# A change to a kernel

A Trainium2 kernel in Tile. Each change is traced through the code before it is run; then its result is given, and at the end why.

## The inputs

The reference program's inputs, by name, type and shape:

~~~text
x: float32 [64, 32, 256]
itok_B_1_198: int32 [64]
itok_B_0_7: int32 [64]
itok_B_0_6: int32 [64]
itok_B_0_15: int32 [64]
L0_cond_weights: float32 [200, 32, 32]
L0_attn_Wq: float32 [2048, 256]
L0_attn_Wk: float32 [2048, 256]
L0_attn_Wv: float32 [2048, 256]
L0_attn_Wg: float32 [2048, 256]
L0_attn_Wo: float32 [256, 2048]
L0_attn_Ws1: float32 [16, 256]
L0_attn_Ws2: float32 [1024, 16]
L0_attn_bs2: float32 [1024]
L0_attn_g_norm_weight: float32 [128]
L0_cond2_Wg: float32 [256, 1024]
L0_cond2_Wu: float32 [256, 1024]
L0_cond2_Wd: float32 [1024, 256]
L0_cond2_Ag: float32 [8, 256, 16]
L0_cond2_Bg: float32 [8, 16, 1024]
L0_cond2_Au: float32 [8, 256, 16]
L0_cond2_Bu: float32 [8, 16, 1024]
L0_cond2_Ad: float32 [8, 1024, 16]
L0_cond2_Bd: float32 [8, 16, 256]
L0_ffn_w1: float32 [682, 256]
L0_ffn_w3: float32 [682, 256]
L0_ffn_w2: float32 [256, 682]
L1_cond_W: float32 [256, 256]
L1_cond_A: float32 [8, 16, 256]
L1_cond_Bm: float32 [8, 256, 16]
L1_cond_scalings: float32 [8]
L1_attn_W_qkv: float32 [256, 768]
L1_attn_b_qkv: float32 [768]
L1_attn_W_dense: float32 [256, 256]
L1_attn_b_dense: float32 [256]
L1_cond2_W: float32 [16, 256, 256]
L1_cond2_b: float32 [16, 256]
L1_ffn_w_gate_up: float32 [1408, 256]
L1_ffn_w_down: float32 [256, 704]
~~~

## The kernel

This version passes the check below. Parts that the changes do not touch are left out, as marked.

~~~python
from contextlib import ExitStack
import numpy as np
import concourse.bass as bass
import concourse.tile as tile
from concourse import mybir
from concourse._compat import with_exitstack
F32 = mybir.dt.float32
I32 = mybir.dt.int32
AF = mybir.ActivationFunctionType
ALU = mybir.AluOpType
AX = mybir.AxisListType
P = 128
B = 64
T = 32
D = 256
NG = 16
ROUND = 12582912.0
_CONST = {}
_NCONST = 0
for _name, _n in (
    ("ident", 128), ("pair", 64), ("cos", 32), ("sin", 32), ("cos4", 4),
    ("sin4", 4), ("causal", 32), ("blk4", 4), ("blk8", 8), ("quad", 4), ("own8", 8), ("odd", 2), ("p_mod32", 1), ("p", 1), ("p_mod16", 1),
# ... lines 23 to 26 left out
_IDX = {"cond_tok": (0, 16), "lora": (16, 80), "lora2": (80, 144), "expert": (144, 208), "expert_tok": (208, 224)}
_NIDX = 224
# ... lines 29 to 32 left out
    def put(name, a):
        lo, hi = _CONST[name]
        c[:, lo:hi] = np.asarray(a, f).reshape(P, hi - lo)
    same = p[:, None] // T == p[None, :] // T
# ... lines 37 to 73 left out
):
    nc = tc.nc
    MULT, ADD, SUB, MAX, MIN = ALU.mult, ALU.add, ALU.subtract, ALU.max, ALU.min
    ctx.enter_context(tc.manual_schedule())
    keep = ctx.enter_context(tc.tile_pool(name="keep", bufs=1))
    psum = ctx.enter_context(tc.tile_pool(name="psum", bufs=8, space=bass.MemoryType.PSUM))
    def bank():
        return psum.tile([P, 512], F32, tag="ps", name="ps")
    ct = keep.tile([P, _NCONST], F32, tag="ct", name="ct")
    it = keep.tile([P, _NIDX], I32, tag="it", name="it")
    nc.sync.dma_start(out=it[:, :16], in_=idxs[:, :16])
    nc.scalar.dma_start(out=ct, in_=consts)
    def const(name):
        lo, hi = _CONST[name]
        return ct[:, lo:hi]
    ident = const("ident")
    xq = [keep.tile([P, 2, D], F32, tag=f"x{q}", name=f"x{q}") for q in range(8)]
    def load_x(first, last):
        for q in range(first, last):
            nc.sync.dma_start(
                out=xq[q], in_=x_in[q * 256 : (q + 1) * 256, :].rearrange("(g p) f -> p g f", p=P)
            )
    load_x(0, 2)
    xg = [xq[g // 2][:, g % 2, :] for g in range(NG)]
    itf = keep.tile([P, _NIDX], F32, tag="itf", name="itf")
    def idx(name, of=itf):
        lo, hi = _IDX[name]
        return of[:, lo:hi]
    cidx = keep.tile([P, NG], I32, tag="cidx", name="cidx")
    nc.vector.tensor_copy(idx("cond_tok"), idx("cond_tok", it))
    nc.vector.tensor_scalar(cidx, idx("cond_tok"), 32.0, const("p_mod32"), MULT, ADD)
    scal = keep.tile([P, 1], F32, tag="scal", name="scal")
    gnwt = keep.tile([P, 1], F32, tag="gnwt", name="gnwt")
    ones = keep.tile([P, P], F32, tag="ones", name="ones")
    mhalf = keep.tile([P, 8], F32, tag="mhalf", name="mhalf")
    eidx = keep.tile([P, B], I32, tag="eidx", name="eidx")
    aidx = keep.tile([P, B], I32, tag="aidx", name="aidx")
    bidx = keep.tile([P, 32], I32, tag="bidx", name="bidx")
    bidf = keep.tile([P, 32], F32, tag="bidf", name="bidf")
    didx = keep.tile([P, 8], I32, tag="didx", name="didx")
    didf = keep.tile([P, 8], F32, tag="didf", name="didf")
    lidx = keep.tile([P, 8], I32, tag="lidx", name="lidx")
    lidf = keep.tile([P, 8], F32, tag="lidf", name="lidf")
    fold = keep.tile([P, P], F32, tag="fold", name="fold")
    def small_tables():
# ... lines 119 to 127 left out
        of_pair = keep.tile([P, 32, 2], F32, tag="m6", name="of_pair")
# ... lines 129 to 134 left out
        own = keep.tile([P, 8, 8], F32, tag="m6", name="own")
# ... lines 136 to 142 left out
        of_chunk = keep.tile([P, 8, 8], F32, tag="m6", name="of_chunk")
# ... lines 144 to 149 left out
    slots = ctx.enter_context(tc.tile_pool(name="slots", bufs=10))
    def slot(name, shape):
        return slots.tile(shape, F32, tag="slot", name=name)
    kept = ctx.enter_context(tc.tile_pool(name="kept", bufs=1))
    f1 = kept.tile([P, 2, 768], F32, tag="f1", name="f1")
    f3 = kept.tile([P, 2, 768], F32, tag="f3", name="f3")
    f2w = kept.tile([P, 6, D], F32, tag="f2w", name="f2w")
    f13 = kept.tile([P, 2, P], F32, tag="f13", name="f13")
    guT = kept.tile([P, 2, 1408], F32, tag="guT", name="guT")
    dnT = kept.tile([P, 6, D], F32, tag="dnT", name="dnT")
    def largest(s, r, v):
        nc.vector.tensor_reduce(s, v, AX.X, MAX, apply_absolute_value=True)
        nc.vector.tensor_scalar(s, s, 1.0 / 127.0, 1e-8, MULT, MAX)
        nc.vector.reciprocal(r, s)
    def rounded(v, s, r):
        nc.vector.tensor_scalar(v, v, r, ROUND, MULT, ADD)
        nc.vector.tensor_scalar(v, v, ROUND, 127.0, SUB, MIN)
        nc.vector.tensor_scalar(v, v, -127.0, s, MAX, MULT)
    def prepare(pool):
        for t, src in ((f1, f1T), (f3, f3T), (f2w, f2T)):
            nc.scalar.dma_start(out=t, in_=src.rearrange("(c p) f -> p c f", p=P))
        nc.gpsimd.memset(dnT[:64, 5, :], 0.0)
        rows = [(wgu[k * P : (k + 1) * P, :], D) for k in range(11)]
        rows += [(wdown[k * P : (k + 1) * P, :], 704) for k in range(2)]
        tiles = {}
        def load_row(k):
            if k < len(rows):
                src, n = rows[k]
                t = pool.tile([P, n], F32, tag=f"row{n}", name=f"row{n}", bufs=2 if n == D else 1)
                nc.scalar.dma_start(out=t, in_=src)
                tiles[k] = t
        for t in (f1, f3, f2w):
            flat = t.rearrange("p c f -> p (c f)")
            part = pool.tile([P, 1], F32, tag="part", name="part")
# ... lines 184 to 188 left out
            s = pool.tile([P, 1], F32, tag="tsc", name="tsc")
            nc.vector.tensor_scalar(s, ps[:, :1], 1.0 / (682 * 256), None, MULT)
            r = pool.tile([P, 1], F32, tag="trc", name="trc")
# ... lines 192 to 203 left out
        for k, (_, n) in enumerate(rows):
            t = tiles.pop(k)
            s = pool.tile([P, 1], F32, tag="qs", name="qs")
            r = pool.tile([P, 1], F32, tag="qr", name="qr")
# ... lines 208 to 228 left out
            if k != 10:
                load_row(k + 2 if k < 10 else k + 1)
    def load(to, src):
        nc.sync.dma_start(out=to, in_=src)
        return to
    mlp = {}
    def load_mlp(part):
        if part == 0:
            for i in range(2):
                mlp["ag", i] = slot(f"ag{i}", [P, 1024])
            mlp["la"] = mlp["ag", 0][:, 768:].rearrange("p (j c i) -> p j c i", j=4, c=2)
            mlp["lbt"] = mlp["ag", 1][:, 768:]
        names = {0: (("cgt", 0), ("cut", 0), ("bx", 0)), 1: (("bx", 1), ("cgt", 1)), 2: (("cut", 1), ("cdt", 0))}
        for key in names.get(part, (("cdt", 1),)):
            name, i = key
            if name == "bx":
                mlp[key] = slot(f"bx{i}", [P, 1024])
                continue
            if name == "cdt":
                mlp[key] = load(
                    slot(f"cdt{i}", [P, 4, D]), cd[i * 512 : (i + 1) * 512, :].rearrange("(c p) f -> p c f", p=P)
                )
            else:
                src = cg if name == "cgt" else cu
                mlp[key] = load(
                    slot(f"{name}{i}", [P, 2, 512]),
                    src[:, i * 512 : (i + 1) * 512].rearrange("(p c) f -> p c f", c=2),
                )
    dram = ctx.enter_context(tc.tile_pool(name="dram", bufs=1, space=bass.MemoryType.DRAM))
    alora = dram.tile([8 * P, 192], F32, tag="alora", name="alora")
    blora = dram.tile([4 * P, 4 * P], F32, tag="blora", name="blora")
    alin = dram.tile([8 * P, 32], F32, tag="alin", name="alin")
    blin = dram.tile([P, D], F32, tag="blin", name="blin")
    own_in = dram.tile([8 * P, D], F32, tag="own_in", name="own_in")
    own_out = dram.tile([8 * P, D], F32, tag="own_out", name="own_out")
    def staged():
        return first.tile([P, D], F32, tag="sg", name="staged", bufs=2)
# ... lines 266 to 283 left out
    def tabulate():
        def ways_in(table, src, lo, rows):
            to = table.rearrange("(a p) v -> p a v", p=P)
            with nc.allow_non_contiguous_dma(reason="ranks of an adapter"):
                nc.sync.dma_start(
                    out=to[:, :, lo : lo + 16], in_=src[rows, :].rearrange("p (a i) -> p a i", i=16)
                )
        def every_other(k):
            return slice(k, D, 2)
# ... lines 293 to 299 left out
        yield
        for i, src in enumerate((ag, au)):
            for k in range(2):
                ways_in(alora, src, k * 32 + i * 16, every_other(k))
            yield
        for k in range(8):
            ways_in(alora, ad, 64 + k * 16, slice(k * P, (k + 1) * P))
            if k % 2:
                yield
        for half in range(2):
            for i, src in enumerate((bg, bu)):
                rows = slice((2 * half + i) * P, (2 * half + i + 1) * P)
                nc.sync.dma_start(
                    out=blora[rows, :].rearrange("p (k f) -> p k f", k=4),
                    in_=src.rearrange("p (k half f) -> p half k f", k=4, half=2)[:, half, :, :],
                )
                yield
    first = ctx.enter_context(tc.tile_pool(name="first", bufs=1))
    chunks = [{} for _ in range(8)]
    def two(ap):
        return ap.rearrange("p (g f) -> p g f", g=2)
    def turned(of, name, pool, bufs=None, groups=(0, 1), to=None):
        ps = bank()
        for gi in groups:
            for c in range(2):
                nc.tensor.transpose(
                    ps[:, c * 256 + gi * P : c * 256 + (gi + 1) * P], of(gi, c), ident
                )
        t = pool.tile([P, 2, 256], F32, tag=name, name=name, bufs=bufs) if to is None else to
        cols = slice(groups[0] * P, (groups[-1] + 1) * P)
        nc.scalar.copy(t[:, :, cols], ps.rearrange("p (c t) -> p c t", c=2)[:, :, cols])
        return t
    def of_batch(m, ch):
        return m[:, ch * 8 : ch * 8 + 8].unsqueeze(2).to_broadcast([P, 8, T])
    def by_batch(ap):
        return ap.rearrange("p (b t) -> p b t", t=T)
    def tokens_in(ch):
        c = chunks[ch]
        third = ch % 3 == 2
        c["xT"] = turned(
            lambda gi, k: xq[ch][:, gi, :].rearrange("p (i two) -> p two i", two=2)[:, k, :],
            "xT3" if third else "xT", w if third else first, 1 if third else 2,
        )
    def tokens_back(ch):
        ps = bank()
        for gi in range(2):
            for k in range(2):
                nc.tensor.transpose(
                    ps[:, gi * 256 + k * P : gi * 256 + (k + 1) * P],
                    chunks[ch]["xT"][:, k, gi * P : (gi + 1) * P], ident,
                )
        nc.scalar.copy(
            xq[ch].rearrange("p g (i two) -> p g two i", two=2), ps.rearrange("p (g two i) -> p g two i", g=2, two=2)
        )
    def gather(to, table, at, held):
        if held:
            row = first.tile([P, 1], I32, tag="at", name="at", bufs=16)
            nc.vector.tensor_copy(row, at)
            at = row
        nc.gpsimd.indirect_dma_start(
            out=to, out_offset=None, in_=table, in_offset=bass.IndirectOffsetOnAxis(ap=at, axis=0)
        )
    def way_in(b):
        return mlp["ag", b // 4][:, b % 4 * 192 : (b % 4 + 1) * 192]
    def fetch_in(ch, b, held=True):
        gather(way_in(b), alora, aidx[:, ch * 8 + b : ch * 8 + b + 1], held)
    def way_out(j):
        return mlp["bx", j // 2][:, j % 2 * 512 : (j % 2 + 1) * 512]
    def fetch_out(ch, j, held=True):
        gather(way_out(j), blora, bidx[:, ch * 4 + j : ch * 4 + j + 1], held)
    def fetch_down(ch, held=True):
        gather(bdt, bd, didx[:, ch : ch + 1], held)
    def fetch_linear(ch):
        rows = slice(ch * P, (ch + 1) * P)
        load(mlp["la"].rearrange("p j c i -> p (j c i)"), own_in[rows, :])
        load(mlp["lbt"], own_out[rows, :])
    def adapters_in(ch):
# ... lines 377 to 387 left out
        c["u1"] = u1 = first.tile([P, 2, 4, T], F32, tag="sg", name="u1", bufs=2)
# ... lines 389 to 392 left out
    def adapters_spread(ch):
# ... lines 394 to 398 left out
        u = first.tile([P, 2, 256], F32, tag="u", name="u")
# ... lines 400 to 404 left out
        c["hT"] = first.tile([P, 8, 256], F32, tag="hT", name="hT")
    def gate_up(ch, k):
        c = chunks[ch]
        part = slice(k % 4 * P, (k % 4 + 1) * P)
        ps = bank()
        c["gu", k] = ps
        for i, name in enumerate(("cgt", "cut")):
            for j in range(2):
                nc.tensor.matmul(
                    ps[:, i * 256 : (i + 1) * 256], lhsT=mlp[name, k // 4][:, j, part],
                    rhs=c["xT"][:, j, :], start=(i == 0 and j == 0), stop=False,
                )
    def gate_up_adapters(ch, g):
# ... lines 418 to 429 left out
        for b, ps in enumerate(banks):
            sg = first.tile([P, 256], F32, tag="sg", name="sg", bufs=2)
            nc.scalar.activation(sg, ps[:, :256], AF.Silu)
            nc.vector.tensor_tensor(c["hT"][:, 4 * g + b, :], ps[:, 256:], sg, MULT)
    def pair_down(ch):
        for gi in range(2):
            nc.scalar.copy(
                adp[:, :, :, gi, :],
                mlp["ag", gi][:, :768].rearrange("p (r v) -> p r v", r=4)[:, :, 64:].rearrange(
                    "p r (k i) -> p r k i", k=8
                ),
            )
# ... lines 442 to 456 left out
    def down(ch):
# ... lines 458 to 470 left out
        yT = big.tile([P, 2, 256], F32, tag="yT", name="yT")
        nc.scalar.copy(yT.rearrange("p c t -> p (c t)"), ps)
        c["yT"] = yT
        c["gT"] = first.tile([P, 8, 256], F32, tag="hT", name="gT")
        nc.vector.memset(c["gT"][64:, 5, :], 0.0)
    def ffn_up(ch, k):
# ... lines 477 to 479 left out
        sg = first.tile([P, 256], F32, tag="sg", name="sg", bufs=2)
# ... lines 481 to 496 left out
    def ffn_down(ch):
        c = chunks[ch]
        ps = bank()
        for k in range(6):
            for i in range(2):
                nc.tensor.matmul(
                    ps[:, i * 256 : (i + 1) * 256], lhsT=f2w[:, k, i::2], rhs=c["gT"][:, k, :],
                    start=(k == 0 and i == 0), stop=(k == 5 and i == 1),
                )
        x = c["xT"].rearrange("p c t -> p (c t)")
        nc.vector.tensor_tensor(x, ps, x, ADD)
    def linear_adapters(ch):
# ... lines 509 to 511 left out
            for j in range(4):
                nc.tensor.matmul(
                    ps[32 * j : 32 * j + 32, :64], lhsT=mlp["la"][:, j, k, :],
                    rhs=c["xT"][:, k, j * 64 : (j + 1) * 64], start=(k == 0), stop=(k == 1),
                )
        xa = big.tile([P, 2, 2, T], F32, tag="xa", name="xa")
        nc.vector.tensor_tensor(
            xa, ps[:, :64].rearrange("p (b t) -> p b t", b=2).unsqueeze(1).to_broadcast([P, 2, 2, T]),
            const("quad").rearrange("p (a b) -> p a b", a=2).unsqueeze(3).to_broadcast([P, 2, 2, T]), MULT,
        )
        c["xa"] = xa
    def linear(ch):
        c = chunks[ch]
        banks = [bank(), bank()]
        for gi in range(2):
            for i in range(2):
                for k in range(2):
                    nc.tensor.matmul(
                        banks[gi][:, i * P : (i + 1) * P], lhsT=lw[:, k, i * P : (i + 1) * P],
                        rhs=c["xT"][:, k, gi * P : (gi + 1) * P], start=(i == 0 and k == 0), stop=False,
                    )
        for i in range(2):
            for gi in range(2):
                rows = slice(64 * gi, 64 * gi + 64)
                nc.tensor.matmul(
                    banks[gi][:, i * P : (i + 1) * P], lhsT=mlp["lbt"][rows, i * P : (i + 1) * P],
                    rhs=c["xa"][rows, :, :, :].rearrange("p a b t -> p (a b t)"), start=False, stop=(i == 1),
                )
        eT = big.tile([P, 2, 256], F32, tag="eT", name="eT", bufs=2)
        for gi in range(2):
            nc.scalar.copy(
                eT[:, :, gi * P : (gi + 1) * P], banks[gi][:, :256].rearrange("p (c t) -> p c t", c=2)
            )
        c["eT"] = eT
    with ExitStack() as s1:
        p1 = s1.enter_context(tc.tile_pool(name="p1", bufs=1))
        work = s1.enter_context(tc.tile_pool(name="work", bufs=2))
        preparing = prepare(s1.enter_context(tc.tile_pool(name="rows", bufs=2)))
        weights = {}
        def load_weights(hq, names=("wq", "wk", "wv", "wg", "wo")):
            got = weights.setdefault(hq, [])
            for name, src in (("wq", wqT), ("wk", wkT), ("wv", wvT), ("wg", wgT)):
                if name not in names:
                    continue
                t = slot(name, [P, 2, 512])
                cols = slice(hq * 512, (hq + 1) * 512)
                if name in ("wv", "wg"):
                    nc.sync.dma_start(out=t, in_=src[:, cols].rearrange("(c p) f -> p c f", p=P))
                else:
                    for c in range(2):
                        halves = src[c * P : (c + 1) * P, cols].rearrange(
                            "p (h half r) -> p half h r", h=4, half=2
                        )
                        for half in range(2):
                            nc.sync.dma_start(
                                out=t[:, c, half * 256 : (half + 1) * 256].rearrange(
                                    "p (h r) -> p h r", h=4
                                ),
                                in_=halves[:, half, :, :],
                            )
                got.append(t)
            if "wo" in names:
                t = slot("wo", [P, 4, D])
                nc.sync.dma_start(
                    out=t, in_=woT[hq * 512 : (hq + 1) * 512, :].rearrange("(h p) m -> p h m", p=P)
                )
                got.append(t)
        def scale_wo(hq):
            t = weights[hq][4]
            nc.vector.tensor_scalar(t, t, gnwt, None, MULT)
        ws1c = p1.tile([P, 2, 16], F32, tag="ws1c", name="ws1c")
        nc.scalar.dma_start(out=ws1c, in_=ws1T.rearrange("(c p) r -> p c r", p=P))
        for name, src, queue in (("wq", wqT, nc.sync), ("wk", wkT, nc.scalar)):
            t, to = slot(f"{name}p", [P, 2, 512]), slot(name, [P, 2, 512])
            queue.dma_start(out=t, in_=src[:, :512].rearrange("(c p) f -> p c f", p=P))
            weights.setdefault(0, []).append(to)
            for c in range(2):
                nc.scalar.copy(
                    to[:, c, :].rearrange("p (half h r) -> p half h r", half=2, h=4),
                    t[:, c, :].rearrange("p (h half r) -> p half h r", h=4, half=2),
                )
        ws2 = p1.tile([P, 1024], F32, tag="ws2", name="ws2")
        for i in range(4):
            nc.sync.dma_start(out=ws2[32 * i : 32 * i + 17, :], in_=ws2T)
        load_x(2, 6)
        load_weights(0, ("wv", "wg"))
        load_x(6, 8)
        nc.sync.dma_start(out=it[:, 16:], in_=idxs[:, 16:])
        nc.sync.dma_start(out=gnwt, in_=gnw)
        load_weights(0, ("wo",))
        nc.sync.dma_start(out=scal, in_=lscal)
        load_weights(1)
        ws1 = p1.tile([P, 2, 4, 32], F32, tag="ws1", name="ws1")
        nc.vector.memset(ws1, 0.0)
        cwt = p1.tile([P, NG, T], F32, tag="cwt", name="cwt")
        def gather_cond(q):
            for g in range(q * 4, q * 4 + 4):
                nc.gpsimd.indirect_dma_start(
                    out=cwt[:, g, :], out_offset=None, in_=condw,
                    in_offset=bass.IndirectOffsetOnAxis(ap=cidx[:, g : g + 1], axis=0),
                )
        hsT = [p1.tile([P, 2, 512], F32, tag=f"hsT{q}", name=f"hsT{q}") for q in range(4)]
        own = first.tile([P, NG, 4, T], F32, tag="hT", name="own")
        def own_weights(lo, hi):
            shape = [P, hi - lo, 4, T]
            nc.vector.tensor_tensor(
                own[:, lo:hi, :, :], cwt[:, lo:hi, :].unsqueeze(2).to_broadcast(shape),
                const("blk4").unsqueeze(1).unsqueeze(3).to_broadcast(shape), MULT,
            )
        def condition(q, halves=(0, 1)):
            banks = [bank(), bank()]
            for gi in range(halves[0] * 2, halves[-1] * 2 + 2):
                g = q * 4 + gi
                for c in range(2):
                    nc.tensor.matmul(
                        banks[c][:, gi * P : (gi + 1) * P],
                        lhsT=xg[g][:, c * P : (c + 1) * P],
                        rhs=own[:, g, :, :].rearrange("p a b -> p (a b)"),
                        start=True, stop=True,
                    )
            cols = slice(halves[0] * 256, halves[-1] * 256 + 256)
            for c in range(2):
                nc.scalar.copy(hsT[q][:, c, cols], banks[c][:, cols])
        rT = [p1.tile([P, 512], F32, tag=f"rT{q}", name=f"rT{q}") for q in range(4)]
        def low_rank(q, halves=(0, 1)):
            cols = slice(halves[0] * 256, halves[-1] * 256 + 256)
            ps = bank()
            for c in range(2):
                nc.tensor.matmul(
                    ps[:, cols], lhsT=ws1[:, c, :, :].rearrange("p i r -> p (i r)"), rhs=hsT[q][:, c, cols],
                    start=(c == 0), stop=(c == 1),
                )
            nc.scalar.activation(rT[q][:, cols], ps[:, cols], AF.Identity, bias=const("row16"))
        for q in range(4):
            gather_cond(q)
        nc.gpsimd.memset(mhalf, -0.5)
        nc.gpsimd.memset(ones, 1.0)
        for i in range(4):
            nc.vector.tensor_copy(ws1[:, :, i, :16], ws1c)
        own_weights(0, 1)
        own_weights(1, 2)
        condition(0, (0,))
        low_rank(0, (0,))
        own_weights(2, 4)
        cosb = const("cos").unsqueeze(1).to_broadcast([P, 16, T])
        sinb = const("sin").unsqueeze(1).to_broadcast([P, 16, T])
        steps = [(hq, q) for hq in range(4) for q in range(8)]
        state = [{} for _ in steps]
        def at(i):
            hq, q = steps[i]
            return hq, q, weights[hq], hsT[q // 2], (q % 2) * 256, state[i]
        def project_qk(i, which, pr):
            hq, q, w, hs, lo, s = at(i)
            wt = w[0 if which == "q" else 1]
            ps = bank()
            for half in range(2):
                for c in range(2):
                    nc.tensor.matmul(
                        ps[:, half * 256 : (half + 1) * 256],
                        lhsT=wt[:, c, half * 256 + pr * P : half * 256 + (pr + 1) * P],
                        rhs=hs[:, c, lo : lo + 256], start=(c == 0), stop=(c == 1),
                    )
            a = work.tile([P, 2, 256], F32, tag="ra", name="ra")
            b = work.tile([P, 2, 256], F32, tag="rb", name="rb")
            def by_t(ap):
                return ap.rearrange("p (b t) -> p b t", t=T)
            nc.vector.tensor_tensor(by_t(a.rearrange("p h t -> p (h t)")), by_t(ps), cosb, MULT)
            nc.vector.tensor_tensor(by_t(b.rearrange("p h t -> p (h t)")), by_t(ps), sinb, MULT)
            t = work.tile([P, 2, 256], F32, tag=f"{which}T", name=f"{which}T", bufs=2)
            nc.gpsimd.tensor_tensor(t[:, 0, :], a[:, 0, :], b[:, 1, :], SUB)
            nc.gpsimd.tensor_tensor(t[:, 1, :], a[:, 1, :], b[:, 0, :], ADD)
            s[which, pr] = t
        def by_parity(ap):
            return ap.rearrange("p (r e d) -> p r e d", r=2, e=2)
        def project_v(i):
            hq, q, w, hs, lo, s = at(i)
            for gi in range(2):
                ps = bank()
                for c in range(2):
                    nc.tensor.matmul(
                        ps, lhsT=hs[:, c, lo + gi * P : lo + (gi + 1) * P], rhs=w[2][:, c, :],
                        start=(c == 0), stop=(c == 1),
                    )
                t = work.tile([P, 512], F32, tag="v", name="v", bufs=2)
                nc.scalar.copy(t, ps)
                s["v", gi] = t
        def project_g(i):
            hq, q, w, hs, lo, s = at(i)
            g = work.tile([P, 4, 256], F32, tag="g", name="g", bufs=1)
            for pr in range(2):
                ps = bank()
                for e in range(2):
                    h = pr * 2 + e
                    for c in range(2):
                        nc.tensor.matmul(
                            ps[:, e * 256 : (e + 1) * 256], lhsT=w[3][:, c, h * P : (h + 1) * P],
                            rhs=hs[:, c, lo : lo + 256], start=(c == 0), stop=(c == 1),
                        )
                nc.scalar.activation(
                    g[:, pr * 2 : pr * 2 + 2, :].rearrange("p e t -> p (e t)"), ps, AF.Silu
                )
            s["g"] = g
        E32 = float(np.exp(np.float32(32.0)))
        def slots_exp(i):
            hq, q, w, hs, lo, s = at(i)
            r = rT[q // 2]
            es = work.tile([P, 4, 256], F32, tag="es", name="es")
            banks = [bank() for _ in range(4)]
            for j in range(4):
                rows = slice(32 * j, 32 * j + 17)
                if j < 2:
                    l, m = r[rows, lo + j * P : lo + (j + 1) * P], ws2[rows, hq * 256 : (hq + 1) * 256]
                else:
                    c0 = hq * 256 + (j - 2) * P
                    l, m = ws2[rows, c0 : c0 + P], r[rows, lo : lo + 256]
                nc.tensor.matmul(banks[j][:, :256], lhsT=l, rhs=m, start=True, stop=True)
# ... lines 728 to 730 left out
        def slots_clip(i):
            flat = state[i]["es"].rearrange("p k m -> p (k m)")
            nc.vector.tensor_scalar(flat, flat, E32, 1.0 / E32, MIN, MAX)
        def quarters(product):
            for e in range(2):
                for at in range(2):
                    out = at ^ e
                    product(e, slice(64 * at, 64 * at + 64), slice(64 * out, 64 * out + 64))
        def cumsum(i):
# ... lines 740 to 742 left out
                def product(e, rows, out):
                    nc.tensor.matmul(
                        banks[e][out, gi * P : (gi + 1) * P].rearrange("p (r m) -> p r m", r=2),
                        lhsT=const("pair")[rows, :],
                        rhs=by_parity(s["es"][:, gi, :])[rows, :, e, :], start=True, stop=True,
                    )
                quarters(product)
            t = work.tile([P, 2, 256], F32, tag="enz", name="enz")
# ... lines 751 to 753 left out
        def scores(i):
            s = state[i]
            banks = [bank(), bank()]
            for gi in range(2):
                for pr in range(2):
                    k = gi * 2 + pr
                    for half in range(2):
                        for e in range(2):
                            r = slice(64 * e, 64 * e + 64)
                            for bp in range(2):
                                tok = slice(gi * P + bp * 64, gi * P + bp * 64 + 64)
                                nc.tensor.matmul(
                                    banks[e][64 * bp : 64 * bp + 64, k * 64 : (k + 1) * 64],
                                    lhsT=s["k", pr][r, half, tok], rhs=s["q", pr][r, half, tok],
                                    start=(half == 0), stop=(half == 1),
                                )
            aT = work.tile([P, 2, 4, 64], F32, tag="aT", name="aT", bufs=1)
# ... lines 771 to 776 left out
        def attend(i):
# ... lines 778 to 781 left out
                def product(e, rows, out):
                    h = pr * 2 + e
                    nc.tensor.matmul(
                        banks[e][out, k * 64 : (k + 1) * 64], lhsT=s["aT"][rows, e, k, :],
                        rhs=s["es"][rows, gi, h * 64 : (h + 1) * 64], start=True, stop=True,
                    )
                quarters(product)
            ok = work.tile([P, 8, 64], F32, tag="ok", name="ok", bufs=1)
# ... lines 790 to 794 left out
            nmx = work.tile([P, 8], F32, tag="nmx", name="nmx")
            nc.vector.tensor_reduce(nmx, ok, AX.X, MAX, negate=True)
            qv = work.tile([P, 8, 64], F32, tag="qv", name="qv", bufs=1)
            rs = work.tile([P, 8], F32, tag="rs", name="rs")
# ... lines 799 to 804 left out
        def weigh(i):
            s = state[i]
            qe = work.tile([P, 512], F32, tag="qe", name="qe", bufs=1)
# ... lines 808 to 812 left out
            e2 = work.tile([P, 2, 2, 2], F32, tag="e2", name="e2")
            rs = s["rs"].rearrange("p (e g r) -> p e g r", e=2, g=2)
            nc.scalar.activation(e2[:, :, :, 0], rs[:, 0], AF.Square, scale=1e-5**0.5)
            for half in range(2):
                here, there = slice(half * 64, half * 64 + 64), slice(64 - half * 64, P - half * 64)
                nc.scalar.activation(e2[here, :, :, 1], rs[there, 1], AF.Square, scale=1e-5**0.5)
            e2 = e2.rearrange("p g r e -> p (g r e)")
            s["qe"], s["e2"] = qe, e2
        def turn_qe(i):
            s = state[i]
            ps = bank()
            for k in range(4):
                nc.tensor.transpose(
                    ps[:, k * P : (k + 1) * P], s["qe"][:, k * P : (k + 1) * P], ident
                )
            t = work.tile([P, 4, P], F32, tag="qeT", name="qeT", bufs=1)
            nc.scalar.copy(t.rearrange("p k t -> p (k t)"), ps)
            s["qeT"] = t
        def mix(i):
# ... lines 832 to 845 left out
            w2T = work.tile([P, 2, 4, 64], F32, tag="w2T", name="w2T", bufs=1)
# ... lines 847 to 852 left out
        def values(i):
# ... lines 854 to 856 left out
            for gi in range(2):
                for h in range(4):
                    for half in range(2):
                        rows = slice(64 * half, 64 * half + 64)
                        k = gi * 4 + h
                        for d in range(2):
                            nc.tensor.matmul(
                                po[half][d * 64 : (d + 1) * 64, k * 64 : (k + 1) * 64],
                                lhsT=s["v", gi][rows, h * P + d * 64 : h * P + (d + 1) * 64],
                                rhs=s["w2T"][rows, h % 2, gi * 2 + h // 2, :], start=True, stop=True,
                            )
            sq = work.tile([P, 8, 2, 64], F32, tag="sq", name="sq", bufs=1)
            for half in range(2):
                nc.scalar.activation(
                    sq[:, :, half, :], po[half].rearrange("p (k t) -> p k t", k=8), AF.Square
                )
            s["sq"] = sq
        def norm(i):
# ... lines 875 to 884 left out
            f = work.tile([P, 8], F32, tag="f", name="f")
            nc.vector.scalar_tensor_tensor(f, sums.rearrange("p (k t) -> p k t", k=8)[:, :, 0], 1.0 / P, s["e2"], MULT, ADD)
            f2 = work.tile([P, 8], F32, tag="f2", name="f2")
            nc.gpsimd.tensor_tensor(f2, f, mhalf, ALU.pow)
            s["f2"] = f2
        def gate(i):
            s = state[i]
            og = work.tile([P, 4, 256], F32, tag="og", name="og", bufs=1)
            to = og.rearrange("p h (g a t) -> p a g h t", g=2, a=2)
            by = s["g"].rearrange("p h (g a t) -> p a g h t", g=2, a=2)
            for half in range(2):
                nc.vector.tensor_tensor(
                    to[:, half], s["po"][half].rearrange("p (g h t) -> p g h t", g=2, h=4), by[:, half], MULT
                )
            s["og"] = og
# ... lines 900 to 917 left out
        def turn(n):
            def on(i, f, *a):
                if 0 <= i < len(steps):
                    f(i, *a)
            def more(*at):
                if n in at:
                    next(beyond)
            def ahead():
                if 2 <= n < len(steps):
                    next(preparing, None)
            N = len(steps)
# ... lines 929 to 943 left out
            on(n - 1, values)
            on(n, attend)
            on(n + 1, cumsum)
            more(N)
            if n >= 5:
                next(owning, None)
            on(n, weigh)
            on(n + 1, project_qk, "q", 1)
            on(n + 1, project_qk, "k", 1)
            on(n - 1, gate)
            on(n, project_v)
            on(n, project_g)
            if n == -1:
                low_rank(0, (1,))
                own_weights(8, 16)
            if n < 2:
                low_rank(n + 2)
            if n == 1:
                small_tables()
                next(preparing)
            ahead()
            more(N - 1)
            on(n, turn_qe)
            ahead()
            on(n - 1, norm)
            more(N)
        def chunk_0():
            tokens_in(0)
            yield
            adapters_in(0)
            yield
            adapters_spread(0)
            for k in range(4):
                gate_up(0, k)
            yield
            gate_up_adapters(0, 0)
            yield
            for k in range(4, 8):
                gate_up(0, k)
            yield
            gate_up_adapters(0, 1)
            yield
        beyond = chunk_0()
        tabulating, owning = tabulate(), own_tables()
        for n in range(-1, len(steps) + 2):
            turn(n)
            if n in (25, 30, 31, 33):
                load_mlp((25, 30, 31, 33).index(n))
            if 26 <= n < 30:
                fetch_in(0, 2 * (n - 26), False)
                fetch_in(0, 2 * (n - 26) + 1, False)
            if 28 <= n < 30:
                fetch_out(0, n - 28, False)
            if n == 30:
                for j in range(2, 4):
                    fetch_out(0, j, False)
            if n >= 3:
                next(tabulating, None)
            if n in (8, 16):
                load_weights(n // 8 + 1)
            if n % 8 == 0 and n < 32:
                scale_wo(n // 8)
        for _ in preparing:
            pass
    w = ctx.enter_context(tc.tile_pool(name="w", bufs=1))
    big = ctx.enter_context(tc.tile_pool(name="big", bufs=1))
    work = ctx.enter_context(tc.tile_pool(name="work2", bufs=2))
    def load_w(name, shape, src):
        return load(w.tile(shape, F32, tag=name, name=name), src)
    bdt = w.tile([P, D], F32, tag="bdt", name="bdt")
    fetch_down(0, False)
    adp = w.tile([P, 4, 8, 2, 16], F32, tag="adp", name="adp")
    fetch_linear(0)
    ud = w.tile([P, 2, 4, T], F32, tag="ud", name="ud")
    lw = load_w("lw", [P, 2, D], lwT.rearrange("(p c) f -> p c f", c=2))
    wqk = w.tile([P, 2, 4, 2, 2, 32], F32, tag="wqk", name="wqk")
    bqk = w.tile([P, 2, 2, 32], F32, tag="bqk", name="bqk")
    with nc.allow_non_contiguous_dma(reason="sixteen columns of a head"):
        for o in range(2):
            for which in range(2):
                for h in range(2):
                    for c in range(2):
                        (nc.sync, nc.scalar)[c].dma_start(
                            out=wqk[:, c, :, o, which, h * 16 : (h + 1) * 16],
                            in_=wqkv[c * P : (c + 1) * P, :].rearrange(
                                "p (o i h s d) -> p o s h i d", o=2, i=4, h=2, s=3
                            )[:, o, which, h, :, :],
                        )
        for i in range(4):
            for o in range(2):
                for which in range(2):
                    load(
                        bqk[32 * i : 32 * i + 32, o, which, :].rearrange("p (h d) -> p h d", h=2),
                        bqkv.rearrange("(o i h s d) -> o i s h d", o=2, i=4, h=2, s=3)[
                            o, i, which, :, :
                        ].partition_broadcast(32),
                    )
        wv = w.tile([P, 2, 16, 16], F32, tag="wv2", name="wv2")
        for c in range(2):
            load(wv[:, c, :, :], wqkv[c * P : (c + 1) * P, :].rearrange("p (h s d) -> p s h d", s=3, d=16)[:, 2, :, :])
        bv = load_w("bv", [P, 16, 16], bqkv.rearrange("(h s d) -> s h d", s=3, d=16)[2, :, :].partition_broadcast(P))
    dw = load_w("dw", [P, 2, D], wdense.rearrange("(c p) f -> p c f", p=P))
    db = load_w("db", [P, 2], bdense.rearrange("(p two) -> p two", two=2))
    vt = w.tile([P, 2, 16, 16], F32, tag="vt", name="vt")
    def queries_keys(ch):
        c = chunks[ch]
        qk = work.tile([P, 2, 4, 128], F32, tag="qk", name="qk", bufs=1)
        for gi in range(2):
            ps = bank()
            for b in range(4):
                for k in range(2):
                    for i in range(4):
                        nc.tensor.matmul(
                            ps[32 * i : 32 * i + 32, b * P : (b + 1) * P],
                            lhsT=c["eT"][:, k, gi * P + b * T : gi * P + (b + 1) * T],
                            rhs=wqk[:, k, i, :, :, :].rearrange("p o s d -> p (o s d)"),
                            start=(k == 0), stop=(k == 1),
                        )
            nc.vector.tensor_tensor(
                qk[:, gi, :, :], ps.rearrange("p (b f) -> p b f", b=4),
                bqk.rearrange("p o s d -> p (o s d)").unsqueeze(1).to_broadcast([P, 4, P]), ADD,
            )
        ra = work.tile([P, 64, 4], F32, tag="ra4", name="ra4", bufs=1)
        rb = work.tile([P, 64, 4], F32, tag="rb4", name="rb4", bufs=1)
        flat = qk.rearrange("p g b f -> p (g b f)")
        v = flat.rearrange("p (x d) -> p x d", d=16)
        def freq(name, lo, n):
            return const(name)[:, lo : lo + n].unsqueeze(1).to_broadcast([P, 64, n])
        nc.vector.tensor_tensor(ra, v[:, :, 0:4], freq("cos4", 0, 4), MULT)
        nc.vector.tensor_tensor(rb[:, :, 0:2], v[:, :, 2:4], freq("sin4", 0, 2), MULT)
        nc.vector.tensor_tensor(rb[:, :, 2:4], v[:, :, 0:2], freq("sin4", 2, 2), MULT)
        nc.vector.tensor_tensor(v[:, :, 0:4], ra, rb, ADD)
        qkT = work.tile([P, 16, 2, T], F32, tag="qkT", name="qkT", bufs=1)
        nc.vector.transpose(qkT.rearrange("p k s t -> p (k s t)"), flat)
        kb = work.tile([P, 16, 2, T], F32, tag="kb", name="kb", bufs=1)
        nc.scalar.activation(kb[:, :, 0, :], qkT[:, :, 1, :], AF.Copy, scale=const("head2")[:, 0:1])
        nc.vector.tensor_scalar(kb[:, :, 1, :], qkT[:, :, 1, :], const("head2")[:, 1:2], None, MULT)
        c["qkT"], c["kb"] = qkT, kb
    def project_values(ch):
        c = chunks[ch]
        ps = bank()
        for gi in range(2):
            for k in range(2):
                nc.tensor.matmul(
                    ps[:, gi * 256 : (gi + 1) * 256], lhsT=c["eT"][:, k, gi * P : (gi + 1) * P],
# ... lines 1089 to 1094 left out
    def attn_scores(ch, k):
# ... lines 1096 to 1110 left out
        s = work.tile([P, 2, 16, T], F32, tag="sc", name="sc", bufs=1)
# ... lines 1112 to 1118 left out
        mx = work.tile([P, 32], F32, tag="mx2", name="mx2")
# ... lines 1120 to 1122 left out
    def attn_exp(ch):
        c = chunks[ch]
        flat = c["s"].rearrange("p h j -> p (h j)")
        nc.scalar.activation(flat, flat, AF.Exp, scale=0.25)
    def attn_weights(ch):
        c = chunks[ch]
        rs = work.tile([P, 32], F32, tag="rs2", name="rs2")
        nc.vector.tensor_reduce(rs, c["s"], AX.X, ADD)
        nc.vector.reciprocal(rs, rs)
        nc.vector.tensor_tensor(c["s"], c["s"], rs.unsqueeze(2).to_broadcast([P, 32, T]), MULT)
        pT = work.tile([P, 32, T], F32, tag="pT", name="pT", bufs=1)
        nc.vector.transpose(pT.rearrange("p h t -> p (h t)"), c["s"].rearrange("p h j -> p (h j)"))
        c["pT"] = pT
    def attn_values(ch, heads=4):
        c = chunks[ch]
        banks = [bank() for _ in range(4)]
        tiles = 8 // heads
        for gi in range(2):
            for o in range(2):
                for i in range(tiles):
                    h = o * 8 + i * heads
                    to, n = slice(i * P // tiles, (i + 1) * P // tiles), heads * T
                    for b in range(4):
                        r = slice(32 * b, 32 * b + 32)
                        k = gi * 2 + o
                        nc.tensor.matmul(
                            banks[b][to, k * n : (k + 1) * n],
                            lhsT=vt[r, gi, h : h + heads, :].rearrange("p h d -> p (h d)"),
                            rhs=c["pT"][r, gi * 16 + h : gi * 16 + h + heads, :].rearrange("p h t -> p (h t)"),
                            start=True, stop=True,
                        )
        aoT = work.tile([P, 4, 4, T], F32, tag="aoT", name="aoT", bufs=1)
# ... lines 1155 to 1177 left out
    def fetch(ch, b, held=True):
        got = experts.setdefault(ch, {})
        if b < 8:
            at, table = eidx[:, ch * 8 + b : ch * 8 + b + 1], ew
            t = work.tile([P, 2, D], F32, tag="we", name="we", bufs=8)
            to = t.rearrange("p c f -> p (c f)")
            got[b] = t
        else:
            at, table = idx("expert_tok", it)[:, ch * 2 + b - 8 : ch * 2 + b - 7], eb
            if b == 8:
                got[8] = work.tile([P, 2, D], F32, tag="eb", name="eb", bufs=1)
            to = got[8][:, b - 8, :]
        gather(to, table, at, held)
    def run_experts(ch, groups=(0, 1)):
        c = chunks[ch]
# ... lines 1193 to 1203 left out
        if groups[0] == 0:
            c["y"] = work.tile([P, 2, D], F32, tag="y", name="y", bufs=1)
            c["y3T"] = work.tile([P, 2, 256], F32, tag="y3T", name="y3T", bufs=1)
# ... lines 1207 to 1210 left out
        s = work.tile([P, 2], F32, tag="ys", name="ys")
        r = work.tile([P, 2], F32, tag="yr", name="yr")
# ... lines 1213 to 1215 left out
    def turn_y(ch, groups=(0, 1)):
        c = chunks[ch]
        turned(lambda gi, k: c["y"][:, gi, k * P : (k + 1) * P], "", None, None, groups, c["y3T"])
    def quant_up(ch, gi):
        c = chunks[ch]
        h = work.tile([P, 704], F32, tag="h", name="h")
        for n in range(2):
            pair = []
            for lo in (n * 352, 704 + n * 352):
                ps = bank()
                for k in range(2):
# ... lines 1227 to 1229 left out
                    )
                pair.append(ps)
            sg = work.tile([P, 352], F32, tag="sg2", name="sg2")
            nc.scalar.activation(sg, pair[0][:, :352], AF.Silu)
            nc.vector.tensor_tensor(h[:, n * 352 : (n + 1) * 352], pair[1][:, :352], sg, MULT)
        c["h", gi] = h
    def quant_h(ch, gi):
        h = chunks[ch]["h", gi]
        s = work.tile([P, 1], F32, tag="hs", name="hs")
        r = work.tile([P, 1], F32, tag="hr", name="hr")
        largest(s, r, h)
        rounded(h, s, r)
    def turn_h(ch, gi):
        c = chunks[ch]
        if gi == 0:
            c["h3T"] = work.tile([P, 2, 6, P], F32, tag="h3T", name="h3T", bufs=1)
        h, h3T = c["h", gi], c["h3T"]
        ps, last = bank(), bank()
        for k in range(4):
            nc.tensor.transpose(ps[:, k * P : (k + 1) * P], h[:, k * P : (k + 1) * P], ident)
        for k, lo in ((0, 512), (1, 576)):
            nc.tensor.transpose(last[:, k * P : (k + 1) * P], h[:, lo : lo + P], ident)
        nc.scalar.copy(h3T[:, gi, 0:4, :], ps.rearrange("p (k t) -> p k t", k=4))
        nc.scalar.copy(h3T[:, gi, 4:6, :], last[:, :256].rearrange("p (k t) -> p k t", k=2))
    def quant_down(ch, gi):
        c = chunks[ch]
        apart = ch >= 5
        if gi == 0:
            c["res"] = work.tile([P, 2, D], F32, tag="res", name="res", bufs=1)
        if gi == 0 or apart:
            c["last"] = bank()
        ps, res = c["last"], c["res"]
        for k in range(6):
            nc.tensor.matmul(
                ps[:, gi * D : (gi + 1) * D], lhsT=c["h3T"][:, gi, k, :], rhs=dnT[:, k, :],
                start=(k == 0), stop=(k == 5),
            )
        if apart:
            nc.vector.tensor_tensor(res[:, gi, :], ps[:, gi * D : (gi + 1) * D], xq[ch][:, gi, :], ADD)
            nc.sync.dma_start(out=out[ch * 256 + gi * P : ch * 256 + (gi + 1) * P, :], in_=res[:, gi, :])
        elif gi == 1:
            nc.vector.tensor_tensor(res, two(ps), xq[ch], ADD)
            nc.sync.dma_start(
                out=out[ch * 256 : (ch + 1) * 256, :].rearrange("(g p) f -> p g f", p=P), in_=res
            )
    def turn2(n):
        def on(i, f, *a):
            if 0 <= i < 8:
                f(i, *a)
        last = n == 7
        begun = n == 0
        def gu(*ks):
            for k in ks:
                if not begun:
                    on(n, gate_up, k)
        if not begun:
            on(n, adapters_in)
        on(n - 1, queries_keys)
        if not begun:
            on(n, adapters_spread)
        if n > 1:
            on(n - 1, project_values)
        for k in range(8):
            gu(k)
            if k == 3:
                if not begun:
                    on(n, gate_up_adapters, 0)
                on(n - 2, run_experts)
                for i in range(4):
                    on(n - 1, attn_scores, i)
            elif k == 5:
                on(n - 1, attn_exp)
                on(n, pair_down)
                for b in range(4):
                    on(n - 1, fetch, b)
                for b in range(8 if begun else 3):
                    on(n + 1, fetch_in, b)
            elif k == 6:
                on(n - 2, turn_y)
        if not begun:
            on(n, gate_up_adapters, 1)
        on(n - 1, attn_weights)
        if n == 1:
            project_values(0)
            tokens_in(2)
        on(n - 2, quant_up, 0)
        on(n - 2, quant_h, 0)
        on(n, down_adapters)
        if not begun:
            for b in range(3, 8):
                on(n + 1, fetch_in, b)
        if not last:
            on(n - 2, quant_up, 1)
            on(n - 2, quant_h, 1)
        on(n, down)
        on(n - 2, tokens_back)
        if n != 1:
            on(n + 1, tokens_in)
        if not last:
            on(n - 2, turn_h, 0)
            on(n - 2, turn_h, 1)
        on(n - 1, attn_values)
        for b in range(4, 8):
            on(n - 1, fetch, b)
        on(n, ffn_up, 0)
        for j in range(2):
            on(n + 1, fetch_out, j)
        on(n, ffn_up, 1)
        for j in range(2, 4):
            on(n + 1, fetch_out, j)
        on(n, ffn_up, 2)
        on(n - 1, fetch, 8)
        on(n - 1, fetch, 9)
        on(n, ffn_up, 3)
        on(n + 1, fetch_down)
        on(n, ffn_up, 4)
        if last:
            on(n - 1, attn_out)
        on(n, ffn_up, 5)
        if last:
            on(n - 2, quant_up, 1)
            on(n - 2, quant_h, 1)
            on(n - 1, run_experts)
            for b in range(4):
                fetch(7, b, False)
        else:
            on(n - 2, quant_down, 0)
        on(n, ffn_down)
        if last:
            on(n - 2, turn_h, 0)
            on(n - 2, turn_h, 1)
        else:
            on(n - 2, quant_down, 1)
            on(n - 1, attn_out)
        on(n, linear_adapters)
        on(n, linear)
        on(n + 1, fetch_linear)
    def drain():
        turn_y(6)
        queries_keys(7)
        for b in (4, 5, 8):
            fetch(7, b)
        quant_up(6, 0)
        for k in range(4):
            attn_scores(7, k)
# ... lines 1375 to 1407 left out
def kernel(**inputs):
# ... lines 1409 to 1411 left out
    def per_token(i):
        return np.repeat(i.reshape(NG, 4).T, T, axis=0)
    def to_all(i):
        return np.broadcast_to(i[None, :], (P, i.shape[0]))
# ... lines 1416 to 1422 left out
    def ranks(m):
        return m.transpose(1, 0, 2).reshape(m.shape[1], -1)
    def padded(m, axis):
        pad = [(0, 0), (0, 0)]
        pad[axis] = (0, 768 - m.shape[axis])
        return np.pad(m, pad)
# ... lines 1429 to 1468 left out
    for name, v in arrays.items():
        v = np.ascontiguousarray(v)
        sent[f"in_{name}"] = v
        args.append(
            nc.dram_tensor(f"in_{name}", v.shape, mybir.dt.from_np(v.dtype), kind="ExternalInput").ap()
        )
    args.append(nc.dram_tensor("out_0", (B * T, D), F32, kind="ExternalOutput").ap())
# ... lines 1476 to 1480 left out
~~~

## The check

Each version is built for the chip and then run in the instruction-level simulator with its race detector on. The run must end, and the outputs must be finite and agree with the reference within bounds. A version can fail by a data race, a semaphore race, a deadlock, NaN or inf, wrong values, a read of memory that it has not written, or a refusal by the build. The simulator fills memory that was never written with NaN and refuses most reads of bytes that still belong to an earlier tile. Tile gives a tile its slot at its first write; tiles of one tag take their slots in the order in which the code first writes them, while other ready work may be reordered; a deadlock over slots is found when the kernel is built.

## Change 1, to the kernel above

~~~diff
--- before.py
+++ after.py
@@ -581,15 +581,19 @@
             nc.vector.tensor_scalar(t, t, gnwt, None, MULT)
         ws1c = p1.tile([P, 2, 16], F32, tag="ws1c", name="ws1c")
         nc.scalar.dma_start(out=ws1c, in_=ws1T.rearrange("(c p) r -> p c r", p=P))
+        as_given = []
         for name, src, queue in (("wq", wqT, nc.sync), ("wk", wkT, nc.scalar)):
-            t, to = slot(f"{name}p", [P, 2, 512]), slot(name, [P, 2, 512])
-            queue.dma_start(out=t, in_=src[:, :512].rearrange("(c p) f -> p c f", p=P))
-            weights.setdefault(0, []).append(to)
+            as_given.append(slot(f"{name}p", [P, 2, 512]))
+            queue.dma_start(out=as_given[-1], in_=src[:, :512].rearrange("(c p) f -> p c f", p=P))
+        def in_order(which):
+            to = slot("w" + "qk"[which], [P, 2, 512])
+            weights.setdefault(0, []).insert(which, to)
             for c in range(2):
                 nc.scalar.copy(
                     to[:, c, :].rearrange("p (half h r) -> p half h r", half=2, h=4),
-                    t[:, c, :].rearrange("p (h half r) -> p half h r", h=4, half=2),
-                )
+                    as_given[which][:, c, :].rearrange("p (h half r) -> p half h r", h=4, half=2),
+                )
+        in_order(0)
         ws2 = p1.tile([P, 1024], F32, tag="ws2", name="ws2")
         for i in range(4):
             nc.sync.dma_start(out=ws2[32 * i : 32 * i + 17, :], in_=ws2T)
@@ -652,6 +656,7 @@
         own_weights(1, 2)
         condition(0, (0,))
         low_rank(0, (0,))
+        in_order(1)
         own_weights(2, 4)
         cosb = const("cos").unsqueeze(1).to_broadcast([P, 16, T])
         sinb = const("sin").unsqueeze(1).to_broadcast([P, 16, T])
@@ -1013,6 +1018,7 @@
     bdt = w.tile([P, D], F32, tag="bdt", name="bdt")
     fetch_down(0, False)
     adp = w.tile([P, 4, 8, 2, 16], F32, tag="adp", name="adp")
+    pair_down(0)
     fetch_linear(0)
     ud = w.tile([P, 2, 4, T], F32, tag="ud", name="ud")
     lw = load_w("lw", [P, 2, D], lwT.rearrange("(p c) f -> p c f", c=2))
@@ -1299,7 +1305,8 @@
                     on(n - 1, attn_scores, i)
             elif k == 5:
                 on(n - 1, attn_exp)
-                on(n, pair_down)
+                if not begun:
+                    on(n, pair_down)
                 for b in range(4):
                     on(n - 1, fetch, b)
                 for b in range(8 if begun else 3):
~~~

### Trace

1. The diff, hunk by hunk.
- Hunk 1: the staging loop becomes two DMAs into `as_given` (wqp, wkp; tag "slot"), plus `in_order(which)`, which makes the ordered tile, inserts it in `weights[0]` and copies with ScalarE. `in_order(0)` is called at once.
- Hunk 2: `in_order(1)` is called after `low_rank(0, (0,))`.
- Hunk 3: `pair_down(0)` is called once `adp` is declared, before `fetch_linear(0)`.
- Hunk 4: `turn2(0)` no longer calls `pair_down`.

2. List indexing. At `in_order(0)`, `weights[0]` becomes [wq]. Then `load_weights(0, ("wv", "wg"))` gives [wq, wv, wg], and `load_weights(0, ("wo",))` gives [wq, wv, wg, wo]. `in_order(1)` does `insert(1, to)`, giving [wq, wk, wv, wg, wo]. The readers use `w[0]`, `w[1]`, `w[2]`, `w[3]` and `weights[hq][4]`. All of them run from `turn(-1)` or later, after the insert. The names are `"w" + "qk"[which]`, so wq and wk. The list is correct.

3. Copy operands. `as_given[which][:, c, :]` is [P, 512] viewed as half, h, r, written to a [P, 512] view of the same shape, SBUF to SBUF in fp32 on ScalarE. These are the same views as before, so the operands are legal. `as_given` is filled in the order wqp, wkp, matching which = 0 and 1.

4. Slots in the version before, for the count. The pool is `tile_pool(name="slots", bufs=10)` with the single tag "slot". First writes in code order: wqp, wq, wkp, wk, wv, wg, wo, then from `load_weights(1)` wq1, wk1, wv1. That makes ten. wg1 is the eleventh and wo1 the twelfth. The tiles wqp and wkp are dead once their copies finish, and both copies stand ahead of `load_weights(1)`, so wg1 and wo1 take those two slots. Ten live tiles remain (five per hq), exactly the pool.

5. Slots in the new version. First writes in code order:
- 1 wqp (`queue.dma_start`, sync)
- 2 wkp (scalar queue)
- 3 wq (copy in `in_order(0)`)
- 4 wv, 5 wg
- 6 wo
- 7 wq1, 8 wk1, 9 wv1, 10 wg1
- 11 wo1
- 12 wk (copy in `in_order(1)`)

The call `load_weights(1)` takes the default names, so it makes five tiles, and it stands before `ws1 = p1.tile(...)`. The call `in_order(1)` comes much later, after `condition(0, (0,))` and `low_rank(0, (0,))`. So wk really is twelfth.

6. Does wo1 get a slot? The only reader of wqp is `in_order(0)`, whose copies wait on nothing but the wqp DMA. After them wqp is released, and wo1 takes that slot. The eleventh request closes.

7. Does wk get a slot? After wo1, the ten slots hold wkp, wq, wv, wg, wo, wq1, wk1, wv1, wg1, wo1. One must be released before the first copy in `in_order(1)` can write `to`. Candidates:
- wkp: its only reader is `in_order(1)` itself, `as_given[which][:, c, :]` with which = 1. Its release follows the second copy (c = 1), while the first copy (c = 0) already needs the slot for wk. wkp therefore waits for wk and wk for wkp.
- wq: read by `project_qk(i, "q", ...)` for the steps (0, 0) to (0, 7), since `steps` has eight q per hq. Its last read is at step 7.
- wv, wg: read by `project_v` and `project_g` through step 7 of hq 0.
- wo: scaled by `scale_wo(0)` at n = 0; its final readers are in lines left out, but they belong to hq 0 steps that come after attention.
- wq1 to wo1: used from step 8 on.

8. Could wq be released without wk? `project_qk` with "k" reads `w[1]`, that is wk, in the early steps, interleaved with "q" calls on TensorE. The printed part of `turn` has `on(n + 1, project_qk, "q", 1)` followed by `on(n + 1, project_qk, "k", 1)`. So the "k" matmul for step 0 comes before the "q" matmul for step 7. The Trainium skill's TensorE page states that MATMULs start and complete in program order, with only LDWEIGHTS pulled ahead. Under `tc.manual_schedule()`, which keeps each engine's instructions in the order written, the step 7 read of wq stands behind a matmul that reads wk. The kernel also enters `tc.manual_schedule()`.

9. Could reordering let wk have its slot before wo1? Tiles of one tag are first written in code order, so wo1 precedes wk. The DMA for wo1 also has nothing to hold it back apart from wqp's release. The code order fixes the twelfth as wk.

10. ScalarE is itself blocked. The copy for wk stands in its stream before `hsT` copies of later `condition` calls, the `Silu` activations and the `v` copies. The Trainium skill's PSUM page says ScalarE queues are strict FIFO. `tc.manual_schedule()` keeps ScalarE's written order at the build too, so nothing later on ScalarE can release anything, which tightens the cycle found in step 7.

11. The remaining hunks: `pair_down(0)`. It reads `mlp["ag", gi][:, :768]`, columns 64 and up of each 192-wide group. Those were filled by `fetch_in(0, ...)` for b = 0 to 7 at n = 26 to 29, so all eight are issued before the call. It writes `adp`, declared one line earlier. `fetch_linear(0)` then writes `mlp["la"]` (ag0 columns 768 on) and `mlp["lbt"]` (ag1 columns 768 on), disjoint from the columns read. In `turn2(0)` the guard `if not begun` skips only n = 0, so chunk 0 still gets exactly one pairing, and n = 1 to 7 keep theirs. The reader in `down_adapters` is left out, but it follows in `turn2(0)`. This hunk raises no fault.

12. Weighing. The list order, operand shapes and `pair_down` move hold up. The slot pool does not: by moving wk's first write behind five more first writes while wkp stays live, demand at that point is eleven tiles for ten slots, and the only tile that could soon die is released by the very instruction that waits. This cycle holds on every schedule, and a deadlock over slots is found when the kernel is built. Forecast: the build reports a deadlock.

Verdict before the run: it deadlocks (chance of passing: 3 in 100).

### Result

The version deadlocked.

~~~text
DeadlockException: Deadlock detected!
Tile wk_251 (needed by I-252, InstTensorCopy from kernel.py::592) is waiting for a slot of tag 'slot' of pool 'slots' (bufs=10); all of that tag's slots are held by wg_146, wg_167, wk_160, wkp_130, wo_152, wo_169, wq_132, wq_155, wv_144, wv_165.
If the tiles on a line above must be live at the same time, raise bufs= for their tag or give some of them another tag.
  line 1483, in kernel: with tile.TileContext(nc) as tc:
~~~

## Trying a fix

Step 7 found this fault: `wk_251` waits for a slot while `wkp_130`, among the ten holders, is released only by the second copy of `in_order(1)`. `wo_169`, the other half of step 9's order, took the slot that `wqp` left.

~~~diff
--- before.py
+++ after.py
@@ -605,5 +605,5 @@
         load_weights(0, ("wo",))
         nc.sync.dma_start(out=scal, in_=lscal)
-        load_weights(1)
+        load_weights(1, ("wq", "wk", "wv", "wg"))
         ws1 = p1.tile([P, 2, 4, 32], F32, tag="ws1", name="ws1")
         nc.vector.memset(ws1, 0.0)
@@ -658,4 +658,5 @@
         low_rank(0, (0,))
         in_order(1)
+        load_weights(1, ("wo",))
         own_weights(2, 4)
         cosb = const("cos").unsqueeze(1).to_broadcast([P, 16, T])
~~~

The first writes now run `wqp`, `wkp`, `wq`, `wv`, `wg`, `wo` and four tiles of `load_weights(1, ...)`, ten in all. `wk` takes the slot of `wqp`, and the second `wo` that of `wkp`. `weights[1]` keeps its order, and no space is added. The second `wo` load waits on copies that need no later sync DMA. The left-out lines of the early `pair_down(0)` remain a small risk. Chance of passing: 92 in 100.

The patched version passed the check.

The pass confirms that `wk` as eleventh first write, with the second `wo` twelfth, fits ten slots; the patched version was not run on a chip. The patch cures the fault and keeps the late `in_order(1)`. It gives up the early issue of the second `wo` load, which now waits for the `wk` copies. The move of `pair_down(0)` ran together with this patch, so this run did not test it alone.

## Why change 1 failed

The rule that decides the case is the check's own: a tile takes its slot at its first write, and tiles of one tag are first written in code order. A source tile keeps its slot until its last read, so its copy's target needs another slot. Before the change, the two source tiles and the two targets of their copies stood at the head of that order, and both copies came before `load_weights(1)` could fill the pool.

On a chip. The build stops while the instructions are being ordered, so no program exists and nothing reaches a chip.

The trace in hindsight. The forecast of a deadlock was right. Step 7 decided it, on the order that steps 5 and 6 gave. One count in step 12 is false: "behind five more first writes". In step 4 `wk` was fourth; in the new order `wv`, `wg`, `wo` and five hq 1 tiles, eight in all, newly precede it. Step 12 also says that the instruction that waits would itself release `wkp`; the first copy waits and the second would release it, as step 7 has it. Step 7 left the last readers of `wo` to lines left out, and step 8 argued only for `wq` and only from the printed part of `turn`; the message settles that none of these tiles is released in time. The pass of the patched version, which keeps `pair_down(0)`, agrees with step 11.

To carry over. When a change delays a tile's first write in a shared-tag pool, recount the first writes in code order against `bufs`, and check that a slot for it comes free through releases that do not themselves wait on the delayed write.
